# A change to a kernel

A Trainium2 kernel in raw Bass. Each change is traced through the code before it is run; then its result is given, and at the end why.

## The inputs

From the reference program:

~~~python
kernel_name = 'mk_early_fusion_d1_tok_img4096_r4_9874d1'
~~~

The reference program's inputs, by name, type and shape:

~~~text
x: float32 [16, 128, 64, 2]
txt: float32 [16, 128, 1024]
L0_tok_log_dt: float32 [128]
L0_tok_B: float32 [128, 64, 2]
L0_tok_inv_A_real: float32 [128, 64]
L0_tok_A_imag: float32 [128, 64]
L0_attn_Win: float32 [128, 1024]
L0_attn_bin: float32 [128]
L0_attn_ln1_w: float32 [4, 128]
L0_attn_ln1_b: float32 [4, 128]
L0_attn_phz_re: float32 [4, 128]
L0_attn_phz_im: float32 [4, 128]
L0_attn_lc_re: float32 [4, 128]
L0_attn_lc_im: float32 [4, 128]
L0_attn_sc_lin: float32 [4, 128]
L0_attn_ln2_w: float32 [4, 128]
L0_attn_ln2_b: float32 [4, 128]
L0_attn_W1: float32 [4, 512, 128]
L0_attn_b1: float32 [4, 512]
L0_attn_W2: float32 [4, 128, 512]
L0_attn_b2: float32 [4, 128]
L0_attn_lnl_w: float32 [128]
L0_attn_lnl_b: float32 [128]
L0_attn_Wout: float32 [1024, 128]
L0_attn_bout: float32 [1024]
L0_ffn_gate_w: float32 [8, 1024]
L0_ffn_base_w: float32 [1024, 1024]
L0_ffn_base_b: float32 [1024]
L0_ffn_lora_A: float32 [8, 16, 1024]
L0_ffn_lora_B: float32 [8, 1024, 16]
~~~

## The kernel

This version passes the check below. Parts that the changes do not touch are left out, as marked.

~~~python
from contextlib import ExitStack
import numpy as np
import concourse.bass as bass
from concourse import mybir
F32 = mybir.dt.float32
F32R = mybir.dt.float32r
BF16 = mybir.dt.bfloat16
U32 = mybir.dt.uint32
ALU = mybir.AluOpType
ACT = mybir.ActivationFunctionType
AX = mybir.AxisListType
P = 128
BATCH = 16
SEQ = 256
TOK = 128
VOC = 1024
KC = VOC // P
STATES = 64
DIM = 128
DFF = 512
FC = DFF // P
# ... lines 22 to 25 left out
NA, NB1, NB0 = 8, 8, 16
NJ = NA + NB1 + NB0
H_CHUNK = 32
# ... lines 29 to 35 stand in the diff
PI2_B = float(np.float32(round((TWO_PI - PI2_A) * 2**21) / 2**21))
PI2_C = float(np.float32(TWO_PI - PI2_A - PI2_B))
ROUND = 1.5 * 2**23
TURN = float(np.nextafter(np.float32(TWO_PI), np.float32(0)))
# ... lines 40 to 43 left out
WF_BASE, WF_AG = 0, KC * VOC
WF_OUT = WF_AG + KC * AG
WF_B = WF_OUT + VOC
N_WF = WF_B + VOC
GROUPS = BATCH // 2
# ... lines 49 to 54 stand in the diff
def free(n):
    return n + 1
def build(nc, log_dt, tok_a, tok_c, txt, win_t, bin_, vecs, b1, w1_t, w2_t, experts, row_bias, out):
    with ExitStack() as whole:
        def sb(ctx, name, shape, dt=F32):
            return ctx.enter_context(nc.sbuf_tensor(name, shape, dt))
        def psum(ctx, name, shape, dt=F32):
            return ctx.enter_context(nc.psum_tensor(name, shape, dt))
        def sem(ctx, name):
            return ctx.enter_context(nc.semaphore(name))
        tok_rows = nc.dram_tensor("tok_rows", (TOK, BATCH, VOC), F32, kind="Internal").ap()
        hT = sb(whole, "hT", [P, BATCH, SEQ])
# ... lines 67 to 73 stand in the diff
        w2 = sb(whole, "w2", [P, FC, DIM])
        rot = sb(whole, "rot", [P, 2, DEPTH, SEQ])
        rot_scaled = sb(whole, "rot_scaled", [P, 2, DEPTH, SEQ])
# ... lines 77 to 83 stand in the diff
            mixer(nc, sb, psum, sem, w1_t, w2_t, experts, hT, ident, center, minus_half, vec, b1_sb, w1, w2,
# ... lines 85 to 91 stand in the diff
        par = sb(ctx, "par", [P, 4, TOK])
        c_re = sb(ctx, "c_re", [P, TOK, BATCH])
        c_im = sb(ctx, "c_im", [P, TOK, BATCH])
# ... lines 95 to 100 stand in the diff
        powers = sb(ctx, "powers", [P, NJ])
        turns = sb(ctx, "turns", [P, H_CHUNK, NJ])
        whole_turns = sb(ctx, "whole_turns", [P, H_CHUNK, NJ])
        mag = sb(ctx, "decay", [P, H_CHUNK, NJ])
        sin = sb(ctx, "sin", [P, H_CHUNK, NJ])
        cos = sb(ctx, "cos", [P, H_CHUNK, NJ])
        w_re = sb(ctx, "w_re", [P, H_CHUNK, NA + NB1])
        w_im = sb(ctx, "w_im", [P, H_CHUNK, NA + NB1])
        n1 = sb(ctx, "n1", [P, H_CHUNK, NB0])
        n2 = sb(ctx, "n2", [P, H_CHUNK, NB0])
        pt = sb(ctx, "pt", [P, 4, H_CHUNK, NA])
        p1 = sb(ctx, "p1", [P, H_CHUNK, NA])
        p2 = sb(ctx, "p2", [P, H_CHUNK, NA])
        x1 = sb(ctx, "x1", [P, RING, H_BLOCK, BATCH, NA])
        x2 = sb(ctx, "x2", [P, RING, H_BLOCK, BATCH, NA])
        y1 = sb(ctx, "y1", [P, RING, H_BLOCK, NB1, NB0])
        y2 = sb(ctx, "y2", [P, RING, H_BLOCK, NB1, NB0])
        vv = sb(ctx, "vv", [P, RING, H_BLOCK, NB1 * NB0])
# ... lines 119 to 134 stand in the diff
        par_in = sem(ctx, "par_in")
        c_in = sem(ctx, "c_in")
        win_in = sem(ctx, "win_in")
# ... lines 138 to 148 stand in the diff
        y2_made = sem(ctx, "y2_made")
        vv_made = sem(ctx, "vv_made")
# ... lines 151 to 162 stand in the diff
        win_done = sem(ctx, "win_done")
# ... lines 164 to 194 stand in the diff
                count[0] += 1
                ins.then_inc(pool_small, 1)
                pool.wait_ge(pool_small, count[0])
# ... lines 198 to 202 left out
            pool.wait_ge(vec_in, 16)
            mul(t(0), v(PHZ_RE), v(PHZ_RE))
            mul(t(1), v(PHZ_IM), v(PHZ_IM))
            step(pool.tensor_tensor(t(0), t(0), t(1), ALU.add))
            step(pool.tensor_tensor(t(2), t(0), half[:], ALU.pow))
# ... lines 208 to 213 stand in the diff
            step(pool.memset(rot[:, 0, :, 0], 1.0))
            step(pool.memset(rot[:, 1, :, 0], 0.0))
            m = 1
# ... lines 217 to 230 left out
            mul(t(1), s_, v(LC_IM))
            step(pool.tensor_tensor(state0[:, 0], t(0), t(1), ALU.subtract))
            mul(t(0), s_, v(LC_RE))
# ... lines 234 to 239 stand in the diff
            pool.memset(ident[:], 0.0).then_inc(consts, 1)
            pool.memset(minus_half[:], -0.5).then_inc(consts, 1)
            pool.iota(powers[:, 0:NA], pattern=[[P, NA]], base=0, channel_multiplier=0,
# ... lines 243 to 247 left out
            pool.memset(eps[:], EPS).then_inc(consts, 1)
            pool.memset(half_pi[:], 0.5 * np.pi).then_inc(consts, 1)
            pool.wait_ge(consts, 2)
            pool.affine_select(out=ident[:], in_=ident[:], compare_op=ALU.not_equal, fill=1.0, base=0,
                               pattern=[[-1, P]], channel_multiplier=1).then_inc(consts, 1)
            pool.sem_inc(x2_made, 1)
# ... lines 254 to 271 stand in the diff
                        p2[:, hs].unsqueeze(2).to_broadcast([P, H_BLOCK, BATCH, NA]), ALU.mult).then_inc(x2_made, 1)
                    pool.wait_ge(vv_made, free(n))
# ... lines 274 to 289 stand in the diff
            def step(ins):
# ... lines 291 to 296 stand in the diff
            step(dve.tensor_scalar(center[:], ident[:], -1.0 / DIM, None, ALU.add))
            dve.wait_ge(act_small, 2)
            step(dve.scalar_tensor_tensor(S(X), S(EAR), -1.0, S(DT), ALU.mult, ALU.mult))
            step(dve.tensor_tensor(S(THETA), par[:, 1], S(DT), ALU.mult))
            step(dve.tensor_scalar(S(K), S(THETA), INV_2PI, ROUND, ALU.mult, ALU.add))
            step(dve.tensor_scalar(S(K), S(K), ROUND, None, ALU.subtract))
            step(dve.scalar_tensor_tensor(S(R), S(K), -PI2_A, S(THETA), ALU.mult, ALU.add))
            step(dve.scalar_tensor_tensor(S(R), S(K), -PI2_B, S(R), ALU.mult, ALU.add))
# ... lines 305 to 315 stand in the diff
            step(dve.tensor_tensor(S(EI), S(EI), S(E), ALU.mult))
            step(dve.tensor_scalar(S(AR), S(EAR), -1.0, None, ALU.mult))
            def complex_times(re, im, a_re, a_im, b_re, b_im, conj):
# ... lines 319 to 327 left out
            step(dve.tensor_tensor(S(TA), S(AR), S(AR), ALU.mult))
            step(dve.tensor_tensor(S(TB), par[:, 1], par[:, 1], ALU.mult))
            step(dve.tensor_tensor(S(A2), S(TA), S(TB), ALU.add))
# ... lines 331 to 380 stand in the diff
                        n1[:, hs].unsqueeze(2).to_broadcast([P, H_BLOCK, NB1, NB0]), ALU.mult).then_inc(y1_made, 1)
# ... lines 382 to 510 stand in the diff
        def buf(name, shape, dt=F32):
            return sb(ctx, name, shape, dt)
        sq = [buf(f"sq{n}", [P, 4, P]) for n in (1, 2)]
        ss = [buf(f"ss{n}", [P, 4]) for n in (1, 2)]
        ve = [buf(f"ve{n}", [P, 4]) for n in (1, 2)]
        rstd = [buf(f"l_rstd{n}", [P, 4]) for n in (1, 2)]
# ... lines 517 to 529 left out
        t_ps = [psum(ctx, f"tl_ps{n}", [P, 4 * P]) for n in (1, 2)]
# ... lines 531 to 535 left out
        ve_made = [sem(ctx, f"lve_made{n}") for n in (1, 2)]
        rstd_made = [sem(ctx, f"lrstd_made{n}") for n in (1, 2)]
# ... lines 538 to 548 left out
        y2_made = sem(ctx, "y2l_made")
# ... lines 550 to 553 left out
        waited = sem(ctx, "l_waited")
# ... lines 555 to 560 left out
        def slots(eng, slot):
            slot(-3, 0, -3, "N")
            slot(-2, 0, -2, "NA")
            slot(-1, 0, -1, "NAB")
            with eng.Fori(0, DEPTH - 1) as l:
                for g in range(GROUPS):
                    slot(GROUPS * l + g, l, g, "NABM")
            for g in range(GROUPS):
                slot(GROUPS * (DEPTH - 1) + g, DEPTH - 1, g, "NABM"[max(0, g + 4 - GROUPS):])
        def carry(eng):
            eng.sem_inc(waited, 1)
        def at(l, g, ahead):
# ... lines 573 to 578 left out
        def _(sp):
            with sp.Fori(0, DEPTH - 1) as l:
                for g in range(GROUPS):
                    n = GROUPS * l + g
                    sp.wait_ge(lo_made, free(n))
                    sp.dma_start(wf_raw[:, g % RING], experts[:, bass.ds(n * WF_PIECE, WF_PIECE)]).then_inc(piece_in[g % RING], 16)
                sp.wait_ge(m_done, FC * GROUPS * l + (FC * GROUPS + FC))
                sp.dma_start(w1[:], w1_t[bass.ds(l + 1, 1)].rearrange("o p f -> (o p) f")).then_inc(w1_in, 16)
                sp.wait_ge(o_done, GROUPS * l + (GROUPS + 1))
                sp.dma_start(w2[:], w2_t[bass.ds(l + 1, 1)].rearrange("o p c f -> (o p) c f")).then_inc(w2_in, 16)
        @block.gpsimd
        def _(pool):
            for k in range(2):
                pool.sem_inc(rstd_made[k], 1)
# ... lines 593 to 595 left out
            def rstd_of(k, u):
                pool.wait_ge(summed[k], made(u, 1))
                carry(pool)
                pool.tensor_scalar(ve[k][:], ss[k][:], 1.0 / DIM, EPS, ALU.mult, ALU.add).then_inc(ve_made[k], 1)
                pool.wait_ge(ve_made[k], u + 1)
                pool.wait_ge(xn_made[k], free(u))
                pool.tensor_tensor(rstd[k][:], ve[k][:], minus_half[:], ALU.pow).then_inc(rstd_made[k], 1)
            def slot(i, l, g, stages):
                if "A" in stages:
                    u = i + 2
                    la, _ = at(l, g, 2)
                    pool.wait_ge(y_made, made(u, 1))
                    pool.wait_ge(z_im_made, 2 * free(u))
                    carry(pool)
                    pool.tensor_tensor(u_im[:], y[:], rot[:, 1, of(la)].to_broadcast([P, 2, SEQ]), ALU.mult).then_inc(u_im_made, 1)
                if "N" in stages:
                    rstd_of(0, i + 3)
                if "A" in stages:
                    pool.wait_ge(z_im_made, 2 * made(u, 1))
                    pool.wait_ge(h1_made, free(u))
                    carry(pool)
                    pool.tensor_tensor(c_im[:], z_im[:], rot_scaled[:, 1, of(la)].to_broadcast([P, 2, SEQ]), ALU.mult).then_inc(c_im_made, 1)
                if "B" in stages:
                    rstd_of(1, i + 1)
                if "M" in stages and not isinstance(l, int):
                    pool.wait_ge(hi_made, i + 1)
                    carry(pool)
                    pool.tensor_tensor(wf[:, 1, bass.ds(i * WF_PIECE, WF_PIECE)], wf_raw[:, g % RING],
                                       wf[:, 0, bass.ds(i * WF_PIECE, WF_PIECE)].bitcast(F32), ALU.subtract).then_inc(lo_made, 1)
            slots(pool, slot)
        @block.vector
        def _(dve):
# ... lines 628 to 634 left out
            def sum_squares(k, u):
                dve.wait_ge(squared[k], made(u, 1))
                dve.wait_ge(rstd_made[k], free(u))
                dve.tensor_reduce(ss[k][:], sq[k][:], AX.X, ALU.add).then_inc(summed[k], 1)
            def normalize(k, u):
                dve.wait_ge(rstd_made[k], made(u, 1))
                dve.wait_ge(turned[k], free(u))
                dve.tensor_tensor(xn[k][:], c_ps[k][:], rstd[k][:].unsqueeze(2).to_broadcast([P, 4, P]), ALU.mult).then_inc(xn_made[k], 1)
            def scans(u, dst, src, part, la, done):
                for n in range(2):
                    dve.tensor_tensor_scan(dst[:, n], rate[:, of(la)].to_broadcast([P, SEQ]), src[:, n],
                                           state0[:, part, of(la)], ALU.mult, ALU.add).then_inc(done, 1)
            def slot(i, l, g, stages):
# ... lines 648 to 680 left out
        def _(act):
# ... lines 682 to 695 left out
            def slot(i, l, g, stages):
                if "A" in stages:
# ... lines 698 to 703 left out
                    act.activation(y[:].rearrange("p n t -> p (n t)"), t_ps[0][:], ACT.Silu, bias=vec[:, of(la), LN1_B],
                                   scale=vec[:, of(la), LN1_W]).then_inc(y_made, 1)
# ... lines 706 to 719 left out
                if "B" in stages:
# ... lines 721 to 725 left out
                    act.activation(y2[:], t_ps[1][:], ACT.Identity, bias=vec[:, of(lb), LN2_B],
                                   scale=vec[:, of(lb), LN2_W]).then_inc(y2_made, 1)
            slots(act, slot)
        @block.tensor
        def _(pe):
# ... lines 731 to 737 left out
            def center_rows(k, u, g):
# ... lines 739 to 744 left out
                for c in range(4):
                    mm = pe.matmul(c_ps[k][:, c], flat[:, c * P:(c + 1) * P], center[:], start=True, stop=True)
                mm.then_inc(centered[k], 1)
            def turn_rows(k, u):
                pe.wait_ge(xn_made[k], made(u, 1))
                pe.wait_ge((y_made, y2_made)[k], free(u))
                for c in range(4):
                    mm = pe.transpose(t_ps[k][:, c * P:(c + 1) * P], xn[k][:, c], ident[:])
                mm.then_inc(turned[k], 1)
            def first(i, j):
# ... lines 755 to 761 left out
            def second(i, g, k):
# ... lines 763 to 765 left out
                mm = pe.matmul(o_ps[:], w2[:, k], s[:, k], start=(k == 0), stop=(k == FC - 1))
                if k == FC - 1:
                    mm.then_inc(o_done, 1)
            def slot(i, l, g, stages):
                if "A" in stages:
                    turn_rows(0, i + 2)
                if "N" in stages:
                    center_rows(0, i + 3, at(l, g, 3)[1])
                if "M" in stages:
                    if g == 0:
                        pe.wait_ge(w1_in, 16 * l + 16)
                    for j in range(3):
                        first(i, j)
                if "B" in stages:
                    center_rows(1, i + 1, at(l, g, 1)[1])
                if "M" in stages:
                    first(i, 3)
                    if g == 0:
                        pe.wait_ge(w2_in, 16 * l + 16)
                    for k in range(FC):
                        second(i, g, k)
                if "B" in stages:
                    turn_rows(1, i + 1)
# ... lines 789 to 796 left out
        bias = buf("bias", [P, 2, VOC])
# ... lines 798 to 812 left out
        xhat = buf("x2hat", [P, VOC])
# ... lines 814 to 854 left out
        xhat_made = sem(ctx, "x_xhat_made")
# ... lines 856 to 878 left out
        TILES = 2 * BATCH
        GATE_STEPS = 10
        def slots(eng, slot):
            with eng.Fori(0, BATCH - 1) as c:
                for p in range(RING):
                    slot(2 * c + p, p, c, 2)
            slot(TILES - 2, 0, BATCH - 1, 1)
            slot(TILES - 1, 1, BATCH - 1, 0)
        def carry(eng):
            eng.sem_inc(x_waited, 1)
# ... lines 889 to 937 left out
            def slot(t, p, c, after):
                if after > 0:
                    row_part(t + 1, 1 - p)
                if after > 1:
                    mixed_part(t + 2, p, c + 1)
# ... lines 943 to 1031 left out
            def slot(t, p, c, after):
                if after > 0:
                    mixed_normal(t + 1)
                gate_pick(t)
                if after > 0:
                    mixed_low(t + 1)
                gate_weigh(t)
                low_rank(t)
                if after > 0:
                    residual(t + 1)
                low_low(t)
                if after > 0:
                    row_normal(t + 1)
                    row_low(t + 1, 1 - p)
                if after > 1:
                    mixed_stats(t + 2)
                finish(t, p)
# ... lines 1049 to 1074 left out
            def slot(t, p, c, after):
                if after > 0:
                    ahead_z(t + 1)
                act.wait_ge(gate_steps, t * GATE_STEPS + 2)
                act.activation(ratio[:], gap[:], ACT.Exp).then_inc(ratio_made, 1)
                act.wait_ge(low_turned, made(t, 1))
                act.wait_ge(r_done, free(t))
                act.activation(low_hi[:], f_ps[:, 2], ACT.Copy).then_inc(low_hi_made, 1)
                if after > 0:
                    ahead_x(t + 1, 1 - p)
# ... lines 1085 to 1146 left out
            def slot(t, p, c, after):
                low_and_gate(t, p)
                if after > 0:
                    turn_zn(t + 1)
                base(t, p, [0, 1])
                if after > 0:
                    output(t + 1)
                base(t, p, [2])
                turn_low(t, after > 0)
                base(t, p, [3, 4, 5])
                if after > 0:
                    turn_rows(t + 1)
                base(t, p, [6, 7])
                if after > 1:
                    pe.wait_ge(low_lo_made, made(t, 1))
                    turn_mixed(t + 2, p, c + 1)
                low_output(t)
# ... lines 1164 to 1209 left out
~~~

## The check

Each version is built for the chip and then run in the instruction-level simulator with its race detector on. The run must end, and the outputs must be finite and agree with the reference within bounds. A version can fail by a data race, a semaphore race, a deadlock, NaN or inf, wrong values, a read of memory that it has not written, or a refusal by the build. The simulator fills memory that was never written with NaN and refuses most reads of bytes that still belong to an earlier tile.

## Change 1, to the kernel above

~~~diff
--- before.py
+++ after.py
@@ -29,7 +29,6 @@
 H_BLOCK = 8
 N_CHUNK = TOK // H_CHUNK
 BLOCKS = H_CHUNK // H_BLOCK
-N_PAIR = BATCH
 TWO_PI = 2.0 * np.pi
 INV_2PI = float(np.float32(1.0 / TWO_PI))
 PI2_A = 6.28125
@@ -49,6 +48,7 @@
 UNIT = 2 * SEQ
 WF_PIECE = N_WF // ((DEPTH - 1) * GROUPS)
 assert WF_PIECE * (DEPTH - 1) * GROUPS == N_WF
+LONG_RING = 4
 RING = 2
 def made(n, ring=RING):
     return n + (1 + ring)
@@ -67,7 +67,6 @@
         ident = sb(whole, "ident", [P, P])
         center = sb(whole, "center", [P, P])
         minus_half = sb(whole, "minus_half", [P, 4])
-        eps = sb(whole, "eps", [P, 1])
         vec = sb(whole, "vec", [P, DEPTH, N_VEC])
         b1_sb = sb(whole, "b1_sb", [P, DEPTH, FC])
         w1 = sb(whole, "w1", [P, DFF])
@@ -77,7 +76,7 @@
         rate = sb(whole, "rate", [P, DEPTH])
         state0 = sb(whole, "state0", [P, 2, DEPTH])
         tokens_and_projection(nc, sb, psum, sem, log_dt, tok_a, tok_c, txt, win_t, bin_, vecs, b1, w1_t, w2_t,
-                              tok_rows, hT, ident, center, minus_half, eps, vec, b1_sb, w1, w2,
+                              tok_rows, hT, ident, center, minus_half, vec, b1_sb, w1, w2,
                               rot, rot_scaled, rate, state0)
         with ExitStack() as late:
             wf = sb(late, "wf", [P, 2, N_WF], F32R)
@@ -85,7 +84,7 @@
                   rot, rot_scaled, rate, state0, wf)
             experts_stage(nc, sb, psum, sem, txt, row_bias, tok_rows, hT, ident, minus_half, vec, wf, out)
 def tokens_and_projection(nc, sb, psum, sem, log_dt, tok_a, tok_c, txt, win_t, bin_, vecs, b1, w1_t, w2_t,
-                          tok_rows, hT, ident, center, minus_half, eps, vec, b1_sb, w1, w2,
+                          tok_rows, hT, ident, center, minus_half, vec, b1_sb, w1, w2,
                           rot, rot_scaled, rate, state0):
     with ExitStack() as ctx:
         ldt = sb(ctx, "ldt", [P, TOK])
@@ -95,6 +94,7 @@
         small = sb(ctx, "small", [P, 24, TOK])
         half = sb(ctx, "half", [P, DEPTH])
         ph = sb(ctx, "ph", [P, 5, DEPTH])
+        eps = sb(ctx, "eps", [P, 1])
         half_pi = sb(ctx, "half_pi", [P, 1])
         alpha = sb(ctx, "alpha", [P, TOK])
         beta = sb(ctx, "beta", [P, TOK])
@@ -119,16 +119,17 @@
         rows_out = sb(ctx, "rows_out", [P, RING, H_BLOCK, P])
         wts = sb(ctx, "win_sb", [P, KC, DIM])
         bin_sb = sb(ctx, "bin_sb", [P, 1])
-        raw = sb(ctx, "raw", [P, RING, 2, VOC])
-        stats = sb(ctx, "stats", [P, RING, 2, 2, 6])
-        mv = sb(ctx, "mv", [P, RING, 2, 2])
-        var_eps = sb(ctx, "var_eps", [P, RING, 2])
-        rstd = sb(ctx, "rstd", [P, RING, 2])
-        xhat = sb(ctx, "xhat", [P, RING, 2, VOC])
-        xT = sb(ctx, "xT", [P, RING, KC, 2 * P])
+        raw = sb(ctx, "raw", [P, LONG_RING, VOC])
+        stats = sb(ctx, "stats", [P, LONG_RING, 2, 6])
+        mv = sb(ctx, "mv", [P, LONG_RING, 2])
+        var_eps = sb(ctx, "var_eps", [P, LONG_RING])
+        rstd = sb(ctx, "rstd", [P, LONG_RING])
+        shift = sb(ctx, "shift", [P, LONG_RING])
+        xhat = sb(ctx, "xhat", [P, RING, VOC])
+        xT = sb(ctx, "xT", [P, RING, KC, P])
         k_ps = [psum(ctx, f"k_ps{i}", [P, 4, P]) for i in range(2)]
         t_ps = [psum(ctx, f"t_ps{i}", [P, 4, P]) for i in range(4)]
-        w_ps = [psum(ctx, f"w_ps{i}", [P, 2, P]) for i in range(2)]
+        w_ps = [psum(ctx, f"w_ps{i}", [P, 512]) for i in range(RING)]
         vec_in = sem(ctx, "vec_in")
         ffn_in = sem(ctx, "ffn_in")
         pool_small = sem(ctx, "pool_small")
@@ -138,11 +139,12 @@
         consts = sem(ctx, "consts")
         act_small = sem(ctx, "act_small")
         dve_small = sem(ctx, "dve_small")
+        turns_steps = sem(ctx, "turns_steps")
         decay_made = sem(ctx, "decay_made")
         mag_made = sem(ctx, "mag_made")
-        chunk_steps = sem(ctx, "chunk_steps")
         sincos_made = sem(ctx, "sincos_made")
-        coef_made = sem(ctx, "coef_made")
+        dve_tables = sem(ctx, "dve_tables")
+        pool_tables = sem(ctx, "pool_tables")
         x1_made = sem(ctx, "x1_made")
         x2_made = sem(ctx, "x2_made")
         y1_made = sem(ctx, "y1_made")
@@ -151,12 +153,13 @@
         k_done = sem(ctx, "k_done")
         k_moved = sem(ctx, "k_moved")
         rows_stored = [sem(ctx, f"rows_stored{i}") for i in range(RING)]
-        raw_in = [sem(ctx, f"raw_in{i}") for i in range(RING)]
+        raw_in = [sem(ctx, f"raw_in{i}") for i in range(LONG_RING)]
         stats_made = sem(ctx, "stats_made")
         waited = sem(ctx, "waited")
         mv_made = sem(ctx, "mv_made")
         ve_made = sem(ctx, "ve_made")
         rstd_made = sem(ctx, "rstd_made")
+        shift_made = sem(ctx, "shift_made")
         xhat_made = sem(ctx, "xhat_made")
         xT_done = sem(ctx, "xT_done")
         xT_moved = sem(ctx, "xT_moved")
@@ -164,31 +167,58 @@
         win_moved = sem(ctx, "win_moved")
         block = ctx.enter_context(nc.Block())
         N_BLOCK = N_CHUNK * BLOCKS
+        TILES = 2 * BATCH
         CONSTS = 9
-        CHUNK_STEPS = 15
+        TURN_STEPS = 4
+        DVE_TABLES = 8
+        POOL_TABLES = 4
+        def slots(eng, slot):
+            def four(q, s4d, n=BLOCKS):
+                for b in range(n):
+                    slot(q, b, s4d)
+            four(0, True)
+            with eng.Fori(1, N_CHUNK - 1) as q:
+                four(q, True)
+            four(N_CHUNK - 1, True)
+            four(N_CHUNK, False)
+            with eng.Fori(N_CHUNK + 1, TILES // BLOCKS) as q:
+                four(q, False)
+            four(TILES // BLOCKS, False, 3)
+        def is_last(q):
+            return isinstance(q, int) and q == N_CHUNK - 1
+        def tile(q, b, lag):
+            t = BLOCKS * q + (b - lag)
+            return None if isinstance(t, int) and not 0 <= t < TILES else t
+        def place(q, b, t, s4d):
+            text = t < BATCH if isinstance(t, int) else s4d
+            return hT[:, bass.ds(t if text else t - BATCH, 1), (P if text else 0):(2 * P if text else P)].rearrange("d o t -> d (o t)")
+        def carry(eng):
+            eng.sem_inc(waited, 1)
         @block.sync
         def _(sp):
             sp.dma_start(ldt[:], log_dt.to_broadcast([P, TOK])).then_inc(par_in, 16)
             for slot in range(2):
                 sp.dma_start(par[slot * STATES:(slot + 1) * STATES], tok_a).then_inc(par_in, 16)
+            sp.dma_start(vec[:], vecs).then_inc(vec_in, 16)
             for part, dst in enumerate((c_re, c_im)):
                 for slot in range(2):
                     sp.dma_start(dst[slot * STATES:(slot + 1) * STATES], tok_c[part]).then_inc(c_in, 16)
-            sp.dma_start(vec[:], vecs).then_inc(vec_in, 16)
+            sp.dma_start(wts[:], win_t).then_inc(win_in, 16)
+            sp.dma_start(bin_sb[:], bin_).then_inc(win_in, 16)
+            with sp.Fori(0, BATCH // LONG_RING) as i:
+                for b in range(LONG_RING):
+                    sp.wait_ge(xhat_made, free(LONG_RING * i + b))
+                    sp.dma_start(raw[:, b], txt[bass.ds(LONG_RING * i + b, 1)].rearrange("o s v -> (o s) v")).then_inc(raw_in[b], 16)
             sp.dma_start(b1_sb[:], b1).then_inc(ffn_in, 16)
             sp.dma_start(w1[:], w1_t[0]).then_inc(ffn_in, 16)
             sp.dma_start(w2[:], w2_t[0]).then_inc(ffn_in, 16)
-            sp.dma_start(wts[:], win_t).then_inc(win_in, 16)
-            sp.dma_start(bin_sb[:], bin_).then_inc(win_in, 16)
+            for r in range(RING):
+                sp.wait_ge(rows_stored[r], 16 * (N_BLOCK // RING + 1))
+            with sp.Fori(0, BATCH // LONG_RING) as i:
+                for b in range(LONG_RING):
+                    sp.wait_ge(xhat_made, free(LONG_RING * i + (b + BATCH)))
+                    sp.dma_start(raw[:, b], tok_rows[:, bass.ds(LONG_RING * i + b, 1)].rearrange("s o v -> s (o v)")).then_inc(raw_in[b], 16)
             sp.wait_ge(ffn_in, 48)
-            for first, src in ((0, txt.rearrange("c s v -> s c v")), (N_PAIR // 2, tok_rows)):
-                if first:
-                    for r in range(RING):
-                        sp.wait_ge(rows_stored[r], 16 * (N_BLOCK // RING + 1))
-                with sp.Fori(0, N_PAIR // 4) as i:
-                    for p in range(RING):
-                        sp.wait_ge(xhat_made, 2 * (2 * i + (first + p)) + 2)
-                        sp.dma_start(raw[:, p], src[:, bass.ds(4 * i + 2 * p, 2), :]).then_inc(raw_in[p], 16)
         def mixer_tables(pool):
             count = [0]
             def step(ins):
@@ -208,6 +238,8 @@
             step(pool.tensor_scalar(t(1), t(0), 1e-37, None, ALU.max))
             step(pool.tensor_tensor(t(1), t(1), minus_half[:], ALU.pow))
             step(pool.tensor_scalar(t(3), t(2), 0.0, None, ALU.is_equal))
+            pool.wait_ge(dve_small, 2)
+            chunk_exponents(pool, 0)
             mul(t(4), v(PHZ_RE), t(1))
             step(pool.tensor_tensor(rot[:, 0, :, 1], t(4), t(3), ALU.add))
             mul(rot[:, 1, :, 1], v(PHZ_IM), t(1))
@@ -234,6 +266,10 @@
             mul(t(1), c, v(LC_IM))
             step(pool.tensor_tensor(t(0), t(0), t(1), ALU.add))
             step(pool.tensor_scalar(state0[:, 1], t(0), -1.0, None, ALU.mult))
+        def chunk_exponents(pool, q):
+            pool.tensor_tensor(
+                mag[:], small[:, 0, bass.ds(q * H_CHUNK, H_CHUNK)].unsqueeze(2).to_broadcast([P, H_CHUNK, NJ]),
+                powers[:].unsqueeze(1).to_broadcast([P, H_CHUNK, NJ]), ALU.mult).then_inc(decay_made, 1)
         @block.gpsimd
         def _(pool):
             pool.memset(half[:], 0.5).then_inc(consts, 1)
@@ -254,18 +290,31 @@
             pool.sem_inc(y2_made, 1)
             pool.wait_ge(consts, CONSTS)
             mixer_tables(pool)
-            pool.wait_ge(dve_small, 2)
             pool.wait_ge(c_in, 64)
-            with pool.Fori(0, N_CHUNK) as q:
-                pool.wait_ge(coef_made, free(q))
-                pool.tensor_tensor(
-                    mag[:], small[:, 0, bass.ds(q * H_CHUNK, H_CHUNK)].unsqueeze(2).to_broadcast([P, H_CHUNK, NJ]),
-                    powers[:].unsqueeze(1).to_broadcast([P, H_CHUNK, NJ]), ALU.mult).then_inc(decay_made, 1)
-                pool.wait_ge(coef_made, made(q, 1))
-                for b in range(BLOCKS):
+            def tables(q):
+                hq = bass.ds(q * H_CHUNK, H_CHUNK)
+                ab = slice(0, NA + NB1)
+                base = q * POOL_TABLES
+                pool.wait_ge(mag_made, q + 1)
+                pool.wait_ge(sincos_made, 2 * q + 2)
+                if not (isinstance(q, int) and q == 0):
+                    pool.wait_ge(dve_tables, q * DVE_TABLES)
+                pool.tensor_tensor(w_im[:], mag[:, :, ab], sin[:, :, ab], ALU.mult).then_inc(pool_tables, 1)
+                pool.wait_ge(pool_tables, base + 1)
+                for k, c in ((1, beta), (3, alpha)):
+                    pool.tensor_tensor(pt[:, k], w_im[:, :, 0:NA], c[:, hq].unsqueeze(2).to_broadcast([P, H_CHUNK, NA]),
+                                       ALU.mult).then_inc(pool_tables, 1)
+                pool.wait_ge(pool_tables, base + 3)
+                pool.wait_ge(dve_tables, q * DVE_TABLES + 7)
+                pool.tensor_tensor(p2[:], pt[:, 2], pt[:, 3], ALU.subtract).then_inc(pool_tables, 1)
+                pool.wait_ge(pool_tables, base + 4)
+            def slot(q, b, s4d):
+                if s4d:
                     n = q * BLOCKS + b
                     r = b % RING
                     hs = slice(b * H_BLOCK, (b + 1) * H_BLOCK)
+                    if b == 0:
+                        tables(q)
                     pool.wait_ge(k_done, 2 * free(n))
                     pool.tensor_tensor(
                         x2[:, r], c_im[:, bass.ds(q * H_CHUNK + b * H_BLOCK, H_BLOCK)].unsqueeze(3).to_broadcast([P, H_BLOCK, BATCH, NA]),
@@ -274,16 +323,20 @@
                     pool.tensor_tensor(
                         y2[:, r], w_im[:, hs, NA:].unsqueeze(3).to_broadcast([P, H_BLOCK, NB1, NB0]),
                         n2[:, hs].unsqueeze(2).to_broadcast([P, H_BLOCK, NB1, NB0]), ALU.mult).then_inc(y2_made, 1)
-            with pool.Fori(0, N_PAIR // RING) as i:
-                for p in range(RING):
-                    for j in range(2):
-                        t = 2 * (RING * i + p) + j
-                        pool.wait_ge(mv_made, t + 1)
-                        pool.wait_ge(xhat_made, t + 1)
-                        pool.tensor_tensor(var_eps[:, p, j:j + 1], mv[:, p, j, 1:2], eps[:], ALU.add).then_inc(ve_made, 1)
-                        pool.wait_ge(ve_made, t + 1)
-                        pool.tensor_tensor(rstd[:, p, j:j + 1], var_eps[:, p, j:j + 1], minus_half[:, 0:1],
-                                           ALU.pow).then_inc(rstd_made, 1)
+                t = tile(q, b, 1)
+                if t is not None:
+                    at = (b - 1) % LONG_RING
+                    pool.wait_ge(mv_made, t + 1)
+                    pool.tensor_tensor(var_eps[:, at:at + 1], mv[:, at, 1:2], eps[:], ALU.add).then_inc(ve_made, 1)
+                    pool.wait_ge(ve_made, t + 1)
+                    pool.tensor_tensor(rstd[:, at:at + 1], var_eps[:, at:at + 1], minus_half[:, 0:1], ALU.pow).then_inc(rstd_made, 1)
+                    pool.wait_ge(rstd_made, t + 1)
+                    carry(pool)
+                    pool.tensor_scalar(shift[:, at:at + 1], mv[:, at, 0:1], rstd[:, at:at + 1], -1.0, ALU.mult, ALU.mult).then_inc(shift_made, 1)
+                if s4d and b == 1 and not is_last(q):
+                    pool.wait_ge(dve_tables, (q + 1) * DVE_TABLES)
+                    chunk_exponents(pool, q + 1)
+            slots(pool, slot)
         @block.vector
         def _(dve):
             count = [0]
@@ -291,6 +344,17 @@
                 count[0] += 1
                 ins.then_inc(dve_small, 1)
                 dve.wait_ge(dve_small, count[0])
+            def turns_first(q):
+                hq = bass.ds(q * H_CHUNK, H_CHUNK)
+                dve.tensor_tensor(turns[:], small[:, RHO, hq].unsqueeze(2).to_broadcast([P, H_CHUNK, NJ]),
+                                  powers[:].unsqueeze(1).to_broadcast([P, H_CHUNK, NJ]), ALU.mult).then_inc(turns_steps, 1)
+                dve.wait_ge(turns_steps, q * TURN_STEPS + 1)
+                dve.tensor_scalar(whole_turns[:], turns[:], ROUND, ROUND, ALU.add, ALU.subtract).then_inc(turns_steps, 1)
+            def turns_second(q):
+                dve.wait_ge(turns_steps, q * TURN_STEPS + 2)
+                dve.tensor_tensor(turns[:], turns[:], whole_turns[:], ALU.subtract).then_inc(turns_steps, 1)
+                dve.wait_ge(turns_steps, q * TURN_STEPS + 3)
+                dve.scalar_tensor_tensor(whole_turns[:], turns[:], -1.0, turns[:], ALU.mult, ALU.max).then_inc(turns_steps, 1)
             S = lambda k: small[:, k]
             X, THETA, K, R, RHO, DT, EAR, T, OMT, EM1, E, S2, ER, EI, NR, NI, A2, Q, GR, GI, TA, TB, AR = range(23)
             dve.wait_ge(consts, CONSTS)
@@ -305,11 +369,14 @@
             step(dve.scalar_tensor_tensor(S(R), S(K), -PI2_C, S(R), ALU.mult, ALU.add))
             step(dve.tensor_scalar(S(RHO), S(R), INV_2PI, None, ALU.mult))
             step(dve.tensor_scalar(S(R), S(R), PI_IN, -PI_IN, ALU.min, ALU.max))
-            dve.wait_ge(act_small, 5)
+            turns_first(0)
+            turns_second(0)
+            dve.wait_ge(act_small, 3)
             step(dve.tensor_scalar(S(OMT), S(T), -1.0, 1.0, ALU.mult, ALU.add))
             step(dve.reciprocal(S(Q), S(OMT)))
             step(dve.scalar_tensor_tensor(S(EM1), S(T), 2.0, S(Q), ALU.mult, ALU.mult))
             step(dve.tensor_scalar(S(E), S(EM1), 1.0, None, ALU.add))
+            dve.wait_ge(act_small, 5)
             step(dve.tensor_tensor(S(TA), S(S2), S(S2), ALU.mult))
             step(dve.tensor_tensor(S(TA), S(TA), S(E), ALU.mult))
             step(dve.scalar_tensor_tensor(S(ER), S(TA), -2.0, S(EM1), ALU.mult, ALU.add))
@@ -331,50 +398,41 @@
             step(dve.reciprocal(S(Q), S(A2)))
             step(dve.tensor_tensor(S(GR), S(GR), S(Q), ALU.mult))
             step(dve.tensor_tensor(S(GI), S(GI), S(Q), ALU.mult))
-            for slot, (dst, src, f) in enumerate(((alpha, GR, 2.0), (alpha, GI, -2.0), (beta, GI, -2.0), (beta, GR, -2.0))):
-                ps = slice(slot % 2 * STATES, (slot % 2 + 1) * STATES)
+            for slot_, (dst, src, f) in enumerate(((alpha, GR, 2.0), (alpha, GI, -2.0), (beta, GI, -2.0), (beta, GR, -2.0))):
+                ps = slice(slot_ % 2 * STATES, (slot_ % 2 + 1) * STATES)
                 step(dve.tensor_scalar(dst[ps], small[ps, src], f, None, ALU.mult))
             dve.sem_inc(vv_made, RING)
-            dve.sem_inc(coef_made, 1)
-            dve.sem_inc(xhat_made, 2 * RING)
-            with dve.Fori(0, N_CHUNK) as q:
+            dve.wait_ge(c_in, 64)
+            def tables(q):
                 hq = bass.ds(q * H_CHUNK, H_CHUNK)
-                dve.wait_ge(sincos_made, 2 * free(q))
-                dve.tensor_tensor(turns[:], small[:, RHO, hq].unsqueeze(2).to_broadcast([P, H_CHUNK, NJ]),
-                                  powers[:].unsqueeze(1).to_broadcast([P, H_CHUNK, NJ]), ALU.mult).then_inc(chunk_steps, 1)
-                base = q * CHUNK_STEPS
-                dve.wait_ge(chunk_steps, base + 1)
-                dve.tensor_scalar(whole_turns[:], turns[:], ROUND, ROUND, ALU.add, ALU.subtract).then_inc(chunk_steps, 1)
-                dve.wait_ge(chunk_steps, base + 2)
-                dve.tensor_tensor(turns[:], turns[:], whole_turns[:], ALU.subtract).then_inc(chunk_steps, 1)
-                dve.wait_ge(chunk_steps, base + 3)
-                dve.scalar_tensor_tensor(whole_turns[:], turns[:], -1.0, turns[:], ALU.mult, ALU.max).then_inc(chunk_steps, 1)
-                dve.wait_ge(mag_made, made(q, 1))
-                dve.wait_ge(sincos_made, 2 * made(q, 1))
-                dve.wait_ge(x2_made, free(q * BLOCKS))
-                dve.wait_ge(y2_made, free(q * BLOCKS))
                 ab = slice(0, NA + NB1)
                 b0 = slice(NA + NB1, NJ)
                 re, im = slice(0, STATES), slice(STATES, P)
-                dve.tensor_tensor(w_re[:], mag[:, :, ab], cos[:, :, ab], ALU.mult).then_inc(chunk_steps, 1)
-                dve.tensor_tensor(w_im[:], mag[:, :, ab], sin[:, :, ab], ALU.mult).then_inc(chunk_steps, 1)
-                dve.tensor_tensor(n1[re], mag[re, :, b0], cos[re, :, b0], ALU.mult).then_inc(chunk_steps, 1)
-                dve.tensor_tensor(n1[im], mag[im, :, b0], sin[im, :, b0], ALU.mult).then_inc(chunk_steps, 1)
-                dve.scalar_tensor_tensor(n2[re], mag[re, :, b0], -1.0, sin[re, :, b0], ALU.mult, ALU.mult).then_inc(chunk_steps, 1)
-                dve.tensor_tensor(n2[im], mag[im, :, b0], cos[im, :, b0], ALU.mult).then_inc(chunk_steps, 1)
-                dve.wait_ge(chunk_steps, base + 6)
-                al = alpha[:, hq].unsqueeze(2).to_broadcast([P, H_CHUNK, NA])
-                be = beta[:, hq].unsqueeze(2).to_broadcast([P, H_CHUNK, NA])
-                for k, (w, c) in enumerate(((w_re, al), (w_im, be), (w_re, be), (w_im, al))):
-                    dve.tensor_tensor(pt[:, k], w[:, :, 0:NA], c, ALU.mult).then_inc(chunk_steps, 1)
-                dve.wait_ge(chunk_steps, base + 14)
-                dve.tensor_tensor(p1[:], pt[:, 0], pt[:, 1], ALU.add).then_inc(chunk_steps, 1)
-                dve.tensor_tensor(p2[:], pt[:, 2], pt[:, 3], ALU.subtract).then_inc(coef_made, 1)
-                dve.wait_ge(chunk_steps, base + 15)
-                for b in range(BLOCKS):
+                base = q * DVE_TABLES
+                dve.wait_ge(mag_made, q + 1)
+                dve.wait_ge(sincos_made, 2 * q + 2)
+                dve.tensor_tensor(w_re[:], mag[:, :, ab], cos[:, :, ab], ALU.mult).then_inc(dve_tables, 1)
+                dve.tensor_tensor(n1[re], mag[re, :, b0], cos[re, :, b0], ALU.mult).then_inc(dve_tables, 1)
+                dve.wait_ge(dve_tables, base + 1)
+                dve.wait_ge(x2_made, free(BLOCKS * q))
+                for k, c in ((0, alpha), (2, beta)):
+                    dve.tensor_tensor(pt[:, k], w_re[:, :, 0:NA], c[:, hq].unsqueeze(2).to_broadcast([P, H_CHUNK, NA]),
+                                      ALU.mult).then_inc(dve_tables, 1)
+                dve.wait_ge(y2_made, free(BLOCKS * q))
+                dve.tensor_tensor(n1[im], mag[im, :, b0], sin[im, :, b0], ALU.mult).then_inc(dve_tables, 1)
+                dve.scalar_tensor_tensor(n2[re], mag[re, :, b0], -1.0, sin[re, :, b0], ALU.mult, ALU.mult).then_inc(dve_tables, 1)
+                dve.tensor_tensor(n2[im], mag[im, :, b0], cos[im, :, b0], ALU.mult).then_inc(dve_tables, 1)
+                dve.wait_ge(pool_tables, q * POOL_TABLES + 2)
+                dve.wait_ge(dve_tables, base + 7)
+                dve.tensor_tensor(p1[:], pt[:, 0], pt[:, 1], ALU.add).then_inc(dve_tables, 1)
+                dve.wait_ge(dve_tables, base + 8)
+            def slot(q, b, s4d):
+                if s4d:
                     n = q * BLOCKS + b
                     r = b % RING
                     hs = slice(b * H_BLOCK, (b + 1) * H_BLOCK)
+                    if b == 0:
+                        tables(q)
                     dve.wait_ge(k_done, 2 * free(n))
                     dve.tensor_tensor(
                         y1[:, r], w_re[:, hs, NA:].unsqueeze(3).to_broadcast([P, H_BLOCK, NB1, NB0]),
@@ -382,129 +440,140 @@
                     dve.tensor_tensor(
                         x1[:, r], c_re[:, bass.ds(q * H_CHUNK + b * H_BLOCK, H_BLOCK)].unsqueeze(3).to_broadcast([P, H_BLOCK, BATCH, NA]),
                         p1[:, hs].unsqueeze(2).to_broadcast([P, H_BLOCK, BATCH, NA]), ALU.mult).then_inc(x1_made, 1)
+                t = tile(q, b, 0)
+                if t is not None:
+                    dve.wait_ge(raw_in[b], 16 * q + 16)
+                    for k in range(2):
+                        dve.bn_stats(stats[:, b, k], raw[:, b, k * 512:(k + 1) * 512]).then_inc(stats_made, 1)
+                if s4d and not is_last(q):
+                    if b == 0:
+                        dve.wait_ge(sincos_made, 2 * q + 2)
+                        turns_first(q + 1)
+                    if b == 1:
+                        turns_second(q + 1)
+                if t is not None:
+                    dve.wait_ge(stats_made, 2 * t + 2)
+                    carry(dve)
+                    dve.bn_aggr(mv[:, b], stats[:, b].rearrange("p a b -> p (a b)")).then_inc(mv_made, 1)
+                if s4d:
                     dve.wait_ge(y1_made, n + 1)
                     dve.wait_ge(y2_made, made(n, 1))
                     dve.tensor_tensor(vv[:, r], y1[:, r].rearrange("p h a b -> p h (a b)"),
                                       y2[:, r].rearrange("p h a b -> p h (a b)"), ALU.add).then_inc(vv_made, 1)
-            with dve.Fori(0, N_PAIR // RING) as i:
-                for p in range(RING):
-                    m = RING * i + p
-                    dve.wait_ge(raw_in[p], 16 * i + 16)
-                    for j in range(2):
-                        for k in range(2):
-                            dve.bn_stats(stats[:, p, j, k], raw[:, p, j, k * 512:(k + 1) * 512]).then_inc(stats_made, 1)
-                        dve.wait_ge(stats_made, 4 * m + 2 * j + 2)
-                        dve.sem_inc(waited, 1)
-                        dve.bn_aggr(mv[:, p, j], stats[:, p, j].rearrange("p a b -> p (a b)")).then_inc(mv_made, 1)
-                    for j in range(2):
-                        dve.wait_ge(rstd_made, 2 * m + j + 1)
-                        dve.wait_ge(xT_done, 4 * m + 2 * j + 2)
-                        dve.tensor_scalar(xhat[:, p, j], raw[:, p, j], mv[:, p, j, 0:1], rstd[:, p, j:j + 1],
-                                          ALU.subtract, ALU.mult).then_inc(xhat_made, 1)
+            slots(dve, slot)
         @block.scalar
         def _(act):
             X, THETA, K, R, RHO, DT, EAR, T, OMT, EM1, E, S2, ER, EI = range(14)
-            act.sem_inc(mag_made, 1)
-            act.sem_inc(sincos_made, 2)
             for r in range(RING):
                 act.sem_inc(rows_stored[r], 16)
-            act.sem_inc(k_moved, RING)
-            act.sem_inc(xT_moved, 4)
+            act.sem_inc(k_moved, 2)
+            act.sem_inc(xhat_made, LONG_RING)
+            act.sem_inc(xT_moved, 2 * RING)
             act.sem_inc(win_moved, RING)
             act.wait_ge(consts, CONSTS)
             act.wait_ge(par_in, 48)
             act.activation(small[:, DT], ldt[:], ACT.Exp).then_inc(act_small, 1)
             act.activation(small[:, EAR], par[:, 0], ACT.Exp).then_inc(act_small, 1)
+            act.wait_ge(dve_small, 2)
+            act.activation(small[:, T], small[:, X], ACT.Tanh, scale=0.5).then_inc(act_small, 1)
+            def decay(q):
+                act.wait_ge(decay_made, q + 1)
+                act.activation(mag[:], mag[:], ACT.Exp).then_inc(mag_made, 1)
+            def sines(q):
+                act.wait_ge(turns_steps, q * TURN_STEPS + 4)
+                act.activation(sin[:], turns[:], ACT.Sin, scale=TURN).then_inc(sincos_made, 1)
+                act.activation(cos[:], whole_turns[:], ACT.Sin, scale=-TURN, bias=half_pi[:]).then_inc(sincos_made, 1)
+            act.wait_ge(pool_small, 4)
+            act.activation(rate[:], ph[:, 2], ACT.Tanh)
+            decay(0)
             act.wait_ge(dve_small, 10)
-            act.activation(small[:, T], small[:, X], ACT.Tanh, scale=0.5).then_inc(act_small, 1)
             act.activation(small[:, EI], small[:, R], ACT.Sin).then_inc(act_small, 1)
             act.activation(small[:, S2], small[:, R], ACT.Sin, scale=0.5).then_inc(act_small, 1)
-            act.wait_ge(pool_small, 4)
-            act.activation(rate[:], ph[:, 2], ACT.Tanh).then_inc(act_small, 1)
-            with act.Fori(0, N_CHUNK) as q:
-                act.wait_ge(decay_made, q + 1)
-                act.wait_ge(coef_made, free(q))
-                act.activation(mag[:], mag[:], ACT.Exp).then_inc(mag_made, 1)
-                act.wait_ge(chunk_steps, q * CHUNK_STEPS + 4)
-                act.activation(sin[:], turns[:], ACT.Sin, scale=TURN).then_inc(sincos_made, 1)
-                act.activation(cos[:], whole_turns[:], ACT.Sin, scale=-TURN, bias=half_pi[:]).then_inc(sincos_made, 1)
-                for b in range(BLOCKS):
+            sines(0)
+            def slot(q, b, s4d):
+                if s4d:
                     n = q * BLOCKS + b
                     r = b % RING
+                    if b == 2 and not is_last(q):
+                        decay(q + 1)
+                        act.wait_ge(pool_tables, (q + 1) * POOL_TABLES)
+                        act.wait_ge(dve_tables, (q + 1) * DVE_TABLES)
+                        sines(q + 1)
                     act.wait_ge(rows_stored[r], q * (8 * BLOCKS) + 8 * (b - r + RING))
-                    for k in range(2):
-                        act.wait_ge(k_done, 2 * n + (k + 1 + 2 * RING))
-                        act.activation(rows_out[:, r, 4 * k:4 * k + 4], k_ps[k][:], ACT.Copy).then_inc(k_moved, 1)
-                    act.wait_ge(k_moved, 2 * n + (2 + RING))
+                    act.wait_ge(k_done, 2 * n + (1 + 2 * RING))
+                    act.activation(rows_out[:, r, 0:4], k_ps[0][:], ACT.Copy).then_inc(k_moved, 1)
+                t = tile(q, b, 3)
+                if t is not None:
+                    at = (b - 3) % RING
+                    act.wait_ge(win_done, made(t))
+                    carry(act)
+                    act.activation(place(q, b, t, s4d), w_ps[at][:, 0:P], ACT.Identity, bias=bin_sb[:]).then_inc(win_moved, 1)
+                if s4d:
+                    act.wait_ge(k_done, 2 * n + (2 + 2 * RING))
+                    act.activation(rows_out[:, r, 4:8], k_ps[1][:], ACT.Copy).then_inc(k_moved, 1)
+                    act.wait_ge(k_moved, 2 * n + 4)
                     act.dma_start(tok_rows[bass.ds(q * H_CHUNK + b * H_BLOCK, H_BLOCK)].rearrange("h c (a l) -> (c a) h l", l=P),
                                   rows_out[:, r]).then_inc(rows_stored[r], 16)
-            def move_transposed(m, p):
-                for j in range(2):
+                t = tile(q, b, 1)
+                if t is not None:
+                    at = (b - 1) % LONG_RING
+                    act.wait_ge(shift_made, t + 1)
+                    act.wait_ge(xT_done, 2 * free(t))
+                    carry(act)
+                    act.activation(xhat[:, (b - 1) % RING], raw[:, at], ACT.Identity, bias=shift[:, at:at + 1],
+                                   scale=rstd[:, at:at + 1]).then_inc(xhat_made, 1)
+                t = tile(q, b, 2)
+                if t is not None:
+                    at = (b - 2) % RING
+                    act.wait_ge(win_done, free(t))
                     for k in range(2):
-                        n = 2 * j + k
-                        act.wait_ge(xT_done, 4 * m + (n + 1 + 8))
-                        act.wait_ge(win_done, free(m))
-                        act.activation(xT[:, p, 4 * k:4 * k + 4, j * P:(j + 1) * P], t_ps[n][:], ACT.Copy).then_inc(xT_moved, 1)
-            def move_projected(m, p, sample, half):
-                act.wait_ge(win_done, made(m))
-                act.activation(hT[:, bass.ds(sample, 2), half * P:(half + 1) * P], w_ps[p][:], ACT.Identity,
-                               bias=bin_sb[:]).then_inc(win_moved, 1)
+                        act.wait_ge(xT_done, 2 * t + (k + 1 + 2 * RING))
+                        act.activation(xT[:, at, 4 * k:4 * k + 4], t_ps[2 * at + k][:], ACT.Copy).then_inc(xT_moved, 1)
             act.wait_ge(win_in, 32)
-            move_transposed(0, 0)
-            with act.Fori(0, N_PAIR // 4) as i:
-                for p in range(RING):
-                    move_transposed(2 * i + (p + 1), 1 - p)
-                    move_projected(2 * i + p, p, 4 * i + 2 * p, 1)
-            with act.Fori(0, N_PAIR // 4 - 1) as i:
-                for p in range(RING):
-                    move_transposed(2 * i + (p + 1 + N_PAIR // 2), 1 - p)
-                    move_projected(2 * i + (p + N_PAIR // 2), p, 4 * i + 2 * p, 0)
-            move_transposed(N_PAIR - 1, 1)
-            move_projected(N_PAIR - 2, 0, BATCH - 4, 0)
-            move_projected(N_PAIR - 1, 1, BATCH - 2, 0)
+            slots(act, slot)
         @block.tensor
         def _(pe):
             pe.sem_inc(k_done, 2 * RING)
-            pe.sem_inc(xT_done, 4 * RING)
+            pe.sem_inc(xT_done, 2 * RING)
             pe.sem_inc(win_done, RING)
-            with pe.Fori(0, N_CHUNK) as q:
-                for b in range(BLOCKS):
+            def slot(q, b, s4d):
+                def expand(k):
                     n = q * BLOCKS + b
                     r = b % RING
-                    pe.wait_ge(x1_made, n + 1)
-                    pe.wait_ge(x2_made, made(n, 1))
-                    pe.wait_ge(vv_made, made(n))
+                    if k == 0:
+                        pe.wait_ge(x1_made, n + 1)
+                        pe.wait_ge(x2_made, made(n, 1))
+                        pe.wait_ge(vv_made, made(n))
+                    pe.wait_ge(k_moved, 2 * n + (k + 1))
+                    for g in range(4):
+                        h = 4 * k + g
+                        for x in (x1, x2):
+                            mm = pe.matmul(k_ps[k][:, g], x[:, r, h].rearrange("p c a -> p (c a)"), vv[:, r, h],
+                                           start=(x is x1), stop=(x is x2))
+                    mm.then_inc(k_done, 1)
+                if s4d:
+                    expand(0)
+                t = tile(q, b, 3)
+                if t is not None:
+                    at = (b - 3) % RING
+                    pe.wait_ge(xT_moved, 2 * made(t))
+                    pe.wait_ge(win_moved, free(t))
+                    for c in range(KC):
+                        mm = pe.matmul(w_ps[at][:, 0:P], wts[:, c], xT[:, at, c], start=(c == 0), stop=(c == KC - 1))
+                    mm.then_inc(win_done, 1)
+                if s4d:
+                    expand(1)
+                t = tile(q, b, 2)
+                if t is not None:
+                    at = (b - 2) % RING
+                    pe.wait_ge(xhat_made, made(t, LONG_RING))
+                    pe.wait_ge(xT_moved, 2 * free(t))
                     for k in range(2):
-                        pe.wait_ge(k_moved, 2 * n + k + 1)
-                        for g in range(4):
-                            h = 4 * k + g
-                            for x in (x1, x2):
-                                mm = pe.matmul(k_ps[k][:, g], x[:, r, h].rearrange("p c a -> p (c a)"), vv[:, r, h],
-                                               start=(x is x1), stop=(x is x2))
-                        mm.then_inc(k_done, 1)
-            def transpose(m, p):
-                for j in range(2):
-                    pe.wait_ge(xhat_made, 2 * m + (j + 1 + 2 * RING))
-                    for k in range(2):
-                        pe.wait_ge(xT_moved, 4 * m + (2 * j + k + 1))
                         for c in range(4):
-                            mm = pe.transpose(t_ps[2 * j + k][:, c], xhat[:, p, j, (4 * k + c) * P:(4 * k + c + 1) * P], ident[:])
+                            mm = pe.transpose(t_ps[2 * at + k][:, c], xhat[:, at, (4 * k + c) * P:(4 * k + c + 1) * P], ident[:])
                         mm.then_inc(xT_done, 1)
-            def project(m, p):
-                pe.wait_ge(xT_moved, 4 * m + 8)
-                pe.wait_ge(win_moved, free(m))
-                for c in range(KC):
-                    mm = pe.matmul(w_ps[p][:].rearrange("p a b -> p (a b)"), wts[:, c], xT[:, p, c], start=(c == 0), stop=(c == KC - 1))
-                mm.then_inc(win_done, 1)
             pe.wait_ge(win_in, 32)
-            transpose(0, 0)
-            with pe.Fori(0, N_PAIR // RING - 1) as i:
-                for p in range(RING):
-                    transpose(RING * i + (p + 1), 1 - p)
-                    project(RING * i + p, p)
-            transpose(N_PAIR - 1, 1)
-            project(N_PAIR - 2, 0)
-            project(N_PAIR - 1, 1)
+            slots(pe, slot)
 def mixer(nc, sb, psum, sem, w1_t, w2_t, experts, hT, ident, center, minus_half, vec, b1_sb, w1, w2,
           rot, rot_scaled, rate, state0, wf):
     with ExitStack() as ctx:
~~~

### Trace

1. Hunks in diff order.
   - Constants: `N_PAIR` removed, `LONG_RING = 4` added. `eps` moves into the first stage's stack.
   - Buffers: `raw`, `stats`, `mv`, `rstd` and `shift` become rings of 4 single tiles. `xhat` and `xT` become rings of 2. `w_ps` becomes two full banks.
   - Semaphores: `chunk_steps` and `coef_made` give way to `turns_steps`, `dve_tables`, `pool_tables` and `shift_made`.
   - Helpers: `slots`, `tile`, `place` and `carry`.
   - Sync: DMA order, and one raw load per tile.
   - Pool: `chunk_exponents(0)` inside `mixer_tables`, part of the coefficient tables (`w_im`, `pt[1]`, `pt[3]`, `p2`), and `shift`.
   - Vector: turns split in two, the remaining tables, statistics interleaved.
   - Scalar: reordered start, `xhat` as an activation.
   - PE: expansion, projection and transposes interleaved.

2. Space and banks. `raw` stays 16 KiB per partition, `xhat` falls from 16 to 8 KiB and `xT` from 16 to 8 KiB, so space shrinks. PSUM: 2 `k_ps` + 4 `t_ps` + 2 `w_ps` = 8 banks, which fits.

3. Trip counts. `N_CHUNK` = 4, `BLOCKS` = 4, `TILES` = 32. `slots` gives q = 0, 1–2, 3, 4, 5–7, and 8 with b 0..2. At q = 8, lag 1 gives t = 31 at b = 0, lag 2 gives 30 and 31, and lag 3 gives 29, 30, 31. At q = 4, lag 3 gives 13, 14, 15, 16; these are ints, so `place` picks text for the first three and tokens for 16. All 32 tiles pass each stage.

4. Raw ring. `xhat_made` starts at 4 on the scalar engine. A load of tile t waits for t+1, which is xhat of t−4 finished. Tile 4 waits for 5 and tile 31 for 32. The vector wait `raw_in[b], 16 * q + 16` names the right load. Token loads wait for 16·(8+1) = 144 on both `rows_stored`, which is all 8 stores plus the seed.

5. Does dropping the pool's `xhat_made` wait expose `rstd` or `shift`? Writing slot `at` for t waits `mv_made, t + 1`. That `bn_aggr` follows `raw_in`, whose load followed xhat of t−4. The chain closes it.

6. Expansion rings. `k_moved` starts at 2; PE waits 2n+k+1, which is (n−1,k) moved. The store waits 2n+4, which is both halves moved. `rows_stored[r]` for n = 5 (q = 1, b = 1, r = 1) is 32+16 = 48, the seed plus two earlier stores. These agree.

7. Transposes and projection. `xT_done`, `xT_moved` and `win_done` start at 4, 4 and 2. Transposing t waits `xT_moved` 2t+2, which is t−2 moved. Projecting t waits 2t+6, which is its own two moves. Moving `xT` for t waits `win_done` t+1, which is t−2 projected. `xhat` for t waits `xT_done` 2t+2, which is t−2 transposed. PSUM accesses are ordered both ways.

8. Could the slots deadlock? In slot s the scalar engine needs PE's `expand(0)` of s, then projection s−3, then `expand(1)`. PE's `expand(1)` needs only the previous slot's move. Xhat s−1 needs shift s−1, made by the pool in slot s. Through `xhat_made`, the vector engine's raw wait reaches back to scalar slot s−3. `sines(q+1)` at b = 2 needs turns finished at vector b = 1 and tables of q. No cycle appears.

9. Start-up counts. X is `dve_small` step 2, so the pool's exponents and Tanh have it. RHO is step 9 and the clipped R step 10, so `turns_first(0)` and the scalar wait of 10 are satisfied. DT, EAR and T make `act_small` 3; EI and S2 make 5. These match the new vector waits.

10. Table counts. Vector per chunk: `w_re` 1, `n1[re]` 2, `pt[0]` 3, `pt[2]` 4, `n1[im]` 5, two `n2` 6 and 7, `p1` 8. Pool: `w_im` 1, `pt[1]` 2, `pt[3]` 3, `p2` 4. The pool waits for 8q+7 before `p2`; the vector engine waits for 4q+2 before `p1`. Overwrites of `mag`, `sin` and `cos` wait for both tables of the earlier chunk. `n2` waits for `y2_made` 4q+1. These close.

11. New moved reads on the pool: `for k, c in ((1, beta), (3, alpha))` reads `beta` and `alpha`. Who writes them? The vector engine: `step(dve.tensor_scalar(dst[ps], small[ps, src], f, None, ALU.mult))`, at the end of its setup. In the old code the vector engine also read them, behind its own `dve_small` waits.

12. What does the pool wait for before these reads at q = 0? `mag_made` 1 comes from `decay(0)`, fed by the pool's own exponents, which need only `dve_small` 2. `sincos_made` 2 comes from `sines(0)`, behind `turns_steps` 4 and `dve_small` 10. `pool_tables` is the pool's own. `if not (isinstance(q, int) and q == 0)` skips the `dve_tables` wait exactly here. `c_in` is a DMA semaphore.

13. Does any of these imply `alpha` and `beta` exist? `turns_first(0)` and `turns_second(0)` stand before `dve.wait_ge(act_small, 3)`. After them come E, ER, EI, the complex products, two reciprocals, GR and GI, and only then `alpha` and `beta`, far beyond `dve_small` 10. The pool's `vv_made` wait would cover them, since `dve.sem_inc(vv_made, RING)` follows, but it is in `slot` after `tables(q)`. `dve_tables, q * DVE_TABLES + 7` also stands after both reads. At q = 0 nothing printed orders vector write and pool read. The Trainium overview says that the engines are independent and synchronise only through semaphores. A few `mixer_tables` lines are left out, but nothing printed supplies such a wait.

14. Effect: if the pool arrives early, `beta` is unwritten; if late, the values are right by timing alone. For q ≥ 1 the `dve_tables` wait orders it.

15. Weighing: rings, banks and slot order close. The unordered read of `beta` and `alpha` in the pool's `tables(0)` exists on every schedule, so the race detector is the expected first stop. A read of unwritten bytes is the timing-dependent alternative. The forecast is a data race.

Verdict before the run: it fails with a data race (chance of passing: 10 in 100).

### Result

The version failed with a data race.

~~~text
RaceCondition: Single-core race (core 0)
READ(beta) without proper synchronization with prior op WRITE(beta) which is DVE instruction #44, but this READ is only synchronized with DVE instructions through #14.
Prior Instruction I-726 : DVE TensorScalarPtr wait:S[dve_small]>=39 out=[dt.float32@beta_set:[[128, 64], [1, 128]]] in=[dt.float32@small_set+2432:[[3072, 64], [1, 128]], -2] op0=AluOpType.mult reverse0=False op1=AluOpType.bypass reverse1=False apply_transpose=False is_tensor_scalar_addr=False is_scalar_tensor_tensor=False is_tensor_tensor_scan=False negate_second_output=False  update:S[dve_small]++1
Current Instruction I-319 :  PL TensorTensor wait:S[pool_tables]>=1 out=[dt.float32@pt_set+256:[[1024, 128], [1, 256]]] in=[dt.float32@w_im_set:[[512, 128], [16, 32], [1, 8]], dt.float32@beta_set:[[128, 128], [1, 32], [0, 8]]] op=AluOpType.mult  update:S[pool_tables]++1
~~~

## Trying a fix

Steps 11 to 13 found it. Vector instruction #44 is step 40 plus four turn instructions; the pool's `pt[:, 1]` read is ordered only through #14, `turns_steps` 4. At q = 0 it needs `vv_made` at RING, seeded after `alpha` and `beta`; both reads are then covered.

~~~diff
--- before.py
+++ after.py
@@ -300,4 +300,6 @@
                 if not (isinstance(q, int) and q == 0):
                     pool.wait_ge(dve_tables, q * DVE_TABLES)
+                else:
+                    pool.wait_ge(vv_made, RING)
                 pool.tensor_tensor(w_im[:], mag[:, :, ab], sin[:, :, ab], ALU.mult).then_inc(pool_tables, 1)
                 pool.wait_ge(pool_tables, base + 1)
~~~

The seed of `vv_made` follows the last `dve_small` wait, so both tables are complete before the pool reads them. The vector setup needs nothing from the pool's `tables(0)`, so no cycle arises, and the first counted `vv_made` increment waits for a later `y2_made`. Chunks from 1 on keep their `dve_tables` wait. The main risk is a second fault in the reordered rings that this race hid; their printed counts close. Chance of passing: 82 in 100.

The patched version passed the check.

The run confirms that with the wait on `vv_made` at RING the check passes, and it shows no second fault; the patched version was not run on a chip. The patch cures the fault for `beta` and `alpha`. It gives up one overlap: at q = 0 the product into `w_im`, which reads neither, now waits too. The wait could also stand just before `for k, c in ((1, beta), (3, alpha))`.

## Why change 1 failed

The rule that decides the case is that engines are ordered only through semaphores; the Trainium skill's overview states it. A read that moves to another engine loses the order that its old engine's waits gave it.

Before the change the vector engine read both arrays itself, behind its own `step` waits. A chip could read unwritten `beta` if the pool came early; not run.

The trace in hindsight. Steps 11 to 13 decided it: they named the moved reads, the wait skipped at q = 0, and the vector progress that the remaining waits imply.

Step 13 leaned on left-out lines of `mixer_tables`; the message settles that doubt for `beta`. Step 14's early read of unwritten `beta` was not seen: the message names the write as the prior op. The same gap for `alpha` follows from the printed lines, though the message names only `beta`; the patched version's wait covers both. Its run also settles step 8's doubt, since it ends with the same slot order.

To carry over. When a read moves to another engine, list the waits before it on the first trip, where a guard is skipped, and find the last instruction of the writing engine that they cover. A wait for a later product of that engine placed after the read does not help.
